# A change to a kernel

A Trainium2 kernel in Tile for eight cores. Each change is traced through the code before it is run; then its result is given, and at the end why.

## The inputs

From the reference program:

~~~python
kernel_name = 'mk_flamingo_gated_d1_seqx_r4_cf50c5'
~~~

The reference program's inputs, by name, type and shape, before any split over the cores:

~~~text
x: bfloat16 [8, 256, 512]
ctx_2048: bfloat16 [8, 256, 512]
g_xattn: bfloat16 [1]
g_ffn: bfloat16 [1]
L0_xattn_Wq: bfloat16 [512, 512]
L0_xattn_Wk: bfloat16 [128, 512]
L0_xattn_Wv: bfloat16 [128, 512]
L0_xattn_Wfc: bfloat16 [512, 512]
L0_xattn_bfc: bfloat16 [512]
L0_ffn_router_weight: bfloat16 [8, 512]
L0_ffn_sh_gate: bfloat16 [2048, 512]
L0_ffn_sh_up: bfloat16 [2048, 512]
L0_ffn_sh_down: bfloat16 [512, 2048]
L0_ffn_r_gate: bfloat16 [256, 512]
L0_ffn_r_up: bfloat16 [256, 512]
L0_ffn_r_down: bfloat16 [512, 256]
~~~

## The kernel

This version passes the check below.

~~~python
from concourse import mybir
from concourse.masks import make_identity
from concourse.replica_groups import get_cc_xor_peer_info
BF = mybir.dt.bfloat16
F32 = mybir.dt.float32
I32 = mybir.dt.int32
AF = mybir.ActivationFunctionType
OP = mybir.AluOpType
AX = mybir.AxisListType
ALL = ("core_a", "core_b", "hbm")
SHIFT, OFF = 0.28, (-64.0, 60.0)
PAD = 12
S_LO, S_HI = 1e-32, 1e34
def input_shard_spec():
    return {
        "x": (ALL, None, None),
        "ctx_2048": (ALL, None, None),
        "L0_xattn_Wfc": (ALL, None),
        "L0_ffn_sh_gate": (ALL, None),
        "L0_ffn_sh_up": (ALL, None),
        "L0_ffn_sh_down": (None, ALL),
        "L0_ffn_r_gate": (ALL, None),
        "L0_ffn_r_up": (ALL, None),
        "L0_ffn_r_down": (ALL, None),
    }
def kernel(tc, ins, outs):
    nc = tc.nc
    out = outs[0]
    from contextlib import ExitStack
    SP = mybir.EngineType.SP
    PE, ACT, DVE, POOL = mybir.EngineType.PE, mybir.EngineType.Activation, mybir.EngineType.DVE, mybir.EngineType.Pool
    with ExitStack() as ctx:
        cst = ctx.enter_context(tc.sbuf_pool(name="cst", bufs=1))
        wk = ctx.enter_context(tc.sbuf_pool(name="wk", bufs=2))
        ps = ctx.enter_context(tc.psum_pool(name="ps", bufs=1))
        def T(shape, dt, name):
            return cst.tile(shape, dt, name=name)
        def bank(tag, shape, dt=F32, bufs=1):
            return ps.tile(list(shape), dt, name=tag, tag=tag, bufs=bufs)
        SC = lambda shape=(128, 2, 512), dt=F32: bank("sc", shape, dt, bufs=2)
        GU = lambda shape=(128, 512), dt=F32: bank("gu", shape, dt, bufs=2)
        M = lambda shape=(128, 512), dt=F32: bank("m", shape, dt)
        DN = lambda shape=(128, 512), dt=F32: bank("dn", shape, dt)
        cs = lambda c: slice(c * 128, (c + 1) * 128)
        ctx.enter_context(tc.manual_schedule(engines={PE, ACT, DVE, POOL}))
        x_sb = T([128, 2, 512], BF, "x_sb")
        ctx_sb = T([128, 2, 512], BF, "ctx_sb")
        wk_sb = T([128, 512], BF, "wk_sb")
        wv_sb = T([128, 512], BF, "wv_sb")
        wq_sb = T([128, 4, 512], BF, "wq_sb")
        fc_sb = T([64, 512], BF, "fc_sb")
        g_sb = T([128, 2, 512], BF, "g_sb")
        u_sb = T([128, 2, 512], BF, "u_sb")
        d_sb = T([128, 4, 256], BF, "d_sb")
        rg_sb = T([32, 512], BF, "rg_sb")
        ru_sb = T([32, 512], BF, "ru_sb")
        rd_sb = T([64, 256], BF, "rd_sb")
        rt_sb = T([8, 512], BF, "rt_sb")
        bfc_sb = T([128, 512], BF, "bfc_sb")
        gx_sb = T([128, 2], BF, "gx_sb")
        xv = ins["x"][0].rearrange("(t p) d -> p t d", p=128)
        wqv = ins["L0_xattn_Wq"].rearrange("(b p) d -> p b d", p=128)
        gv = ins["L0_ffn_sh_gate"].rearrange("(b p) d -> p b d", p=128)
        uv = ins["L0_ffn_sh_up"].rearrange("(b p) d -> p b d", p=128)
        sp, aq = nc.sync.dma_start, nc.scalar.dma_start
        sp(out=x_sb[:, 0], in_=xv[:, 0])
        aq(out=wq_sb[:, 0:2], in_=wqv[:, 0:2])
        sp(out=wk_sb[:], in_=ins["L0_xattn_Wk"][:, :])
        aq(out=ctx_sb[:], in_=ins["ctx_2048"][0].rearrange("(t p) d -> p t d", p=128))
        sp(out=x_sb[:, 1], in_=xv[:, 1])
        sp(out=fc_sb[:], in_=ins["L0_xattn_Wfc"][:, :])
        sp(out=rg_sb[:], in_=ins["L0_ffn_r_gate"][:, :])
        sp(out=ru_sb[:], in_=ins["L0_ffn_r_up"][:, :])
        sp(out=g_sb[:, 0], in_=gv[:, 0])
        sp(out=u_sb[:, 0], in_=uv[:, 0])
        sp(out=wq_sb[:, 2:4], in_=wqv[:, 2:4])
        sp(out=wv_sb[:], in_=ins["L0_xattn_Wv"][:, :])
        sp(out=gx_sb[:, 0:1], in_=ins["g_xattn"][:].partition_broadcast(128))
        sp(out=gx_sb[:, 1:2], in_=ins["g_ffn"][:].partition_broadcast(128))
        sp(out=g_sb[:, 1], in_=gv[:, 1])
        sp(out=u_sb[:, 1], in_=uv[:, 1])
        sp(out=d_sb[:], in_=ins["L0_ffn_sh_down"].rearrange("(b p) d -> p b d", p=128))
        sp(out=rd_sb[:], in_=ins["L0_ffn_r_down"][:, :])
        sp(out=rt_sb[:], in_=ins["L0_ffn_router_weight"][:, :])
        sp(out=bfc_sb[:], in_=ins["L0_xattn_bfc"][:].partition_broadcast(128))
        wz = T([128, 512], BF, "wz")
        nc.vector.memset(wz[:].bitcast(F32), 0.0)
        mhalf = T([128, 1], F32, "mhalf")
        nc.vector.memset(mhalf[:], -0.5)
        warm = T([128, 1], F32, "warm")
        nc.scalar.activation(warm[:], mhalf[:], AF.Exp)
        ones = T([128, 128], BF, "ones")
        nc.gpsimd.memset(ones[:], 1.0)
        ident = T([128, 128], BF, "ident")
        make_identity(nc, ident[:])
        va = T([128, 2, 8, 17], BF, "va")
        nc.gpsimd.memset(va[:], 1.0)
        par = T([128, 2], F32, "par")
        for r in range(2):
            nc.vector.tensor_reduce(par[:, r:r + 1], ident[:].rearrange("p (j e) -> p j e", e=32)[:, :, 16 * r:16 * r + 16], axis=AX.XY, op=OP.add)
        qm, km = T([128, 1], BF, "qm"), T([128, 1], BF, "km")
        for m_, o in zip((qm, km), OFF):
            nc.vector.memset(m_[64:65, :], o)
        wqT = T([128, 4, 4, 128], BF, "wqT")
        wkT = T([128, 4, 128], BF, "wkT")
        wvT = T([128, 4, 128], BF, "wvT")
        V, A, G = nc.vector.tensor_copy, nc.scalar.copy, nc.gpsimd.tensor_copy
        sts = {}
        def ln_tile(name, n):
            st = T([128, 6 * n + 3], F32, name)
            nc.gpsimd.memset(st[:, 6 * n:6 * n + 2], 0.0)
            nc.gpsimd.memset(st[:, 6 * n + 2:6 * n + 3], 512 * 1e-5)
            sts[name] = st
        ln_tile("sta0", 1)
        ln_tile("sta1", 1)
        ln_tile("stb0", 2)
        ln_tile("stb1", 2)
        def ln_rest(st):
            mv = wk.tile([128, 2], F32, name="mv")
            nc.vector.bn_aggr(mv[:], st[:])
            rs = wk.tile([128, 1], F32, name="rs")
            nc.gpsimd.tensor_tensor(rs[:], mv[:, 1:2], mhalf[:], op=OP.pow)
            return mv, rs
        def ln_apply(src, mv, rs, mid=None):
            xc = wk.tile([128, 512], BF, name="xc")
            nc.vector.tensor_scalar(xc[:], src, mv[:, 0:1], None, op0=OP.subtract)
            if mid is not None:
                mid()
            xn = wk.tile([128, 512], BF, name="xn")
            nc.vector.tensor_scalar(xn[:], xc[:], rs[:], None, op0=OP.mult)
            return xn
        ctxT = T([128, 4, 256], BF, "ctxT")
        xnT = T([128, 2, 4, 128], BF, "xnT")
        kT = T([128, 2, 256], BF, "kT")
        qT = T([128, 2, 512], BF, "qT")
        def wq_T(b, pt):
            for c in range(4):
                nc.tensor.transpose(pt[:, c, :], wq_sb[:, b, cs(c)], ident[:])
        def wq_cp(b, pt, cp):
            cp(wqT[:, :, :, 32 * b:32 * b + 32].rearrange("p c h (g d) -> p c g h d", d=16),
               pt[:].rearrange("p c (g h d) -> p c g h d", g=2, d=16))
        def T4(pt, src, cols=4):
            for c in range(cols):
                nc.tensor.transpose(pt[:, c, :], src[:, cs(c)], ident[:])
        LO, HI, FULL = slice(0, 64), slice(64, 128), slice(0, 128)
        def q_mm(t, rr, pq, hhs=range(4)):
            for hh in hhs:
                for c in range(4):
                    nc.tensor.matmul(pq[rr, cs(hh % (pq.shape[1] // 128))], wqT[:, c, hh, rr], xnT[:, t, c, :], start=(c == 0), stop=(c == 3))
        def q_cp(t, rr, pq, cp, c=slice(0, 512)):
            cp(qT[rr, t, c], pq[rr, c] if pq.shape[1] == 512 else pq[rr, :])
        def k_mm(pk, kt):
            for c in range(4):
                nc.tensor.matmul(pk[:, cs(kt)], wkT[:, c, :], ctxT[:, c, cs(kt)], start=(c == 0), stop=(c == 3))
        def k_cp(pk, r, kt):
            nc.vector.tensor_scalar(kT[:, r, cs(kt)], pk[:, cs(kt)], par[:, r:r + 1], None, op0=OP.mult)
        def heat(tile_, n):
            for _ in range(n):
                nc.tensor.matmul(tile_, ones[:], wz[:, 0:tile_.shape[-1]], start=True, stop=True)
        P = [T([128, 2, 2, 2, 4, 128], BF, f"P{s}") for s in range(2)]
        at = [T([128, 512], BF, f"at{t}") for t in range(2)]
        aT = [T([128, 4, 128], BF, f"aT{t}") for t in range(2)]
        den = T([128, 4, 16], F32, "den")
        def p2_tile(t, s, k, mT=None):
            kt, r2 = k // 2, k % 2
            sc = SC()
            for i in range(2):
                r = slice(64 * s + 32 * i, 64 * s + 32 * i + 32)
                nc.tensor.matmul(sc[:, i, :], kT[r, r2, cs(kt)], qT[r, t, :], start=True, stop=(mT is None))
                if mT is not None:
                    nc.tensor.matmul(sc[:, i, :], mT[0][r, r2, :], mT[1][r], start=False, stop=True)
            nc.scalar.activation(P[s][:, kt, r2].rearrange("p i h q -> p (i h q)"), sc[:].rearrange("p i n -> p (i n)"), AF.Exp,
                                 scale=0.25, bias=cb[:] if mT is None else 0.0)
        def quad(t, k):
            kt, r2 = k // 2, k % 2
            sc = [SC(), SC()]
            for s in range(2):
                for i in range(2):
                    r = slice(64 * s + 32 * i, 64 * s + 32 * i + 32)
                    nc.tensor.matmul(sc[s][:, i, :], kT[r, r2, cs(kt)], qT[r, t, :], start=True, stop=True)
            for s in range(2):
                nc.scalar.activation(P[s][:, kt, r2].rearrange("p i h q -> p (i h q)"), sc[s][:].rearrange("p i n -> p (i n)"), AF.Exp, scale=0.25, bias=cb[:])
        def av(t, s, pool=None):
            po = (pool or M)([128, 16, 17])
            for kt, r2 in ((0, 0), (0, 1), (1, 0), (1, 1)):
                for i in range(2):
                    for hh in range(4):
                        j = 2 * i + r2
                        nc.tensor.matmul(po[:, 4 * j + hh, :], P[s][:, kt, r2, i, hh, :], va[:, kt, 4 * s + j, :],
                                         start=(kt == 0 and j == 0 and hh == 0), stop=(kt == 1 and j == 3 and hh == 3))
            rc = den[:, 2 * t + s, :].rearrange("p (h o) -> p h o", o=1)
            nc.vector.reciprocal(rc, po[:, :, 16:17])
            nc.vector.tensor_tensor(at[t][:, s * 256:(s + 1) * 256].rearrange("p (h d) -> p h d", d=16),
                                    po[:, :, 0:16], rc.broadcast_to([128, 16, 16]), op=OP.mult)
        def at_T(t, s, pool, cp):
            pa = pool([128, 2, 128], BF)
            T4(pa, at[t][:, s * 256:(s + 1) * 256], 2)
            cp(aT[t][:, 2 * s:2 * s + 2, :], pa[:])
        pA = T([128, 512], BF, "pA")
        pB = T([128, 1024], BF, "pB")
        pC = T([128, 1024], BF, "pC")
        pD = T([128, 1152], BF, "pD")
        aA = T([128, 8, 512], BF, "aA")
        aB = T([128, 8, 1024], BF, "aB")
        aC = T([128, 8, 1024], BF, "aC")
        aD = T([128, 8, 1152], BF, "aD")
        rtT = T([128, 4, 8], BF, "rtT")
        def tr(groups, cps, pool=None):
            pt = (pool or GU)([128, sum(n * len(srcs) for _, srcs, n in groups)], BF)
            o = 0
            for _, srcs, n in groups:
                for sap in srcs:
                    nc.tensor.transpose(pt[:, o:o + n], sap, ident[0:n, 0:n])
                    o += n
            o = 0
            for (dst, srcs, n), cp in zip(groups, cps):
                if cp is not None:
                    cp(dst, pt[:, o:o + n * len(srcs)])
                o += n * len(srcs)
        def send(a, p):
            with tc.collective(replica_groups=[list(range(8))], shared_outs=[a[:]], sems=1) as cc:
                inc = cc.remote_dma_broadcast_einops(a[:], p[:], remote_sem=cc.sems[0], repeat="R p f -> S p R f")
                cc.wait_inc(cc.sems[0], inc, acquire=[a[:]])
        bufs = [(aA, pA), (aB, pB), (aC, pC), (aD, pD)]
        wide = ExitStack()
        cc = wide.enter_context(tc.collective(replica_groups=[list(range(8))], shared_outs=[a[:] for a, _ in bufs], sems=len(bufs)))
        def put(i):
            a, p = bufs[i]
            inc = cc.remote_dma_broadcast_einops(a[:], p[:], remote_sem=cc.sems[i], repeat="R p f -> S p R f")
            assert inc == 16
        def take(i):
            cc.wait_inc(cc.sems[i], 16, acquire=[bufs[i][0][:]])
        C4 = lambda t_: [t_[:, cs(c)] for c in range(4)]
        cv = lambda a, o, c, n: a[:, :, o:o + c * n].rearrange("p r (c n) -> p r c n", c=c)
        fcw = cv(aA, 0, 4, 64)
        rgw, ruw = cv(aA, 256, 4, 32), cv(aA, 384, 4, 32)
        gw = [cv(aB, 0, 4, 128), cv(aC, 0, 4, 128)]
        uw = [cv(aB, 512, 4, 128), cv(aC, 512, 4, 128)]
        dw = aD[:, :, 0:1024]
        rdw = cv(aD, 1024, 2, 64)
        rgp = T([128, 2, 4, 128], BF, "rgp")
        rup = T([128, 2, 4, 128], BF, "rup")
        x1 = T([128, 2, 512], F32, "x1")
        xn2T = T([128, 2, 4, 128], BF, "xn2T")
        tg = T([128, 2], F32, "tg")
        tgh = T([128, 1], F32, "tgh")
        bt = T([128, 512], F32, "bt")
        xb = T([128, 2, 512], F32, "xb")
        def fc_mm(t, s, pf):
            for h in range(2):
                for c in (2 * s, 2 * s + 1):
                    nc.tensor.matmul(pf[h][:], aT[t][:, c, :], fcw[:, 4 * h:4 * h + 4, c, :], start=(c == 0), stop=(c == 3))
        def chain1(t, pf):
            st = sts[f"stb{t}"]
            hc = [slice(256 * h, 256 * h + 256) for h in range(2)]
            for h in range(2):
                nc.vector.scalar_tensor_tensor(x1[:, t, hc[h]], pf[h][:].rearrange("p r n -> p (r n)"), tg[:, 0:1], xb[:, t, hc[h]], op0=OP.mult, op1=OP.add)
            for h in range(2):
                nc.vector.bn_stats(st[:, 6 * h:6 * h + 6], x1[:, t, hc[h]])
            return ln_rest(st)
        def chain2(t, ln, mid=None):
            return ln_apply(x1[:, t, :], *ln, mid)
        def chain3(t, xn2, pool, cp=V):
            pa = pool([128, 4, 128], BF)
            T4(pa, xn2)
            cp(xn2T[:, t], pa[:])
        ys = [T([128, 8, 512], BF, f"ys{t}") for t in range(2)]
        CUTS = [(0, 128), (128, 256), (256, 384), (384, 448), (448, 512)]
        yh = [T([128, 8, 256], BF, f"yh{i}") for i in range(2)]
        hs = [[T([128, 2, 128], BF, f"h{t}{k}") for k in range(9)] for t in range(2)]
        cw = [T([128, 1], F32, f"cw{t}") for t in range(2)]
        rhs = lambda t, c: xn2T[:, t, c, :]
        def router(t):
            pl = M([128, 8])
            for c in range(4):
                nc.tensor.matmul(pl[:], rhs(t, c), rtT[:, c, :], start=(c == 0), stop=(c == 3))
            top = wk.tile([128, 8], F32, name="top")
            nc.vector.max(top[:], pl[:])
            nt = wk.tile([128, 1], F32, name="nt")
            nc.vector.tensor_scalar(nt[:], top[:, 0:1], -1.0, None, op0=OP.mult)
            e2 = wk.tile([128, 2], F32, name="e2")
            sm = wk.tile([128, 1], F32, name="sm")
            nc.scalar.activation(e2[:], top[:, 0:2], AF.Exp, bias=nt[:], accum_out=sm[:])
            def rest():
                rs = wk.tile([128, 1], F32, name="rsm")
                nc.vector.reciprocal(rs[:], sm[:])
                w2 = wk.tile([128, 2], F32, name="w2")
                nc.vector.tensor_scalar(w2[:], e2[:], rs[:], None, op0=OP.mult)
                nc.vector.tensor_reduce(cw[t][:], w2[:], axis=AX.X, op=OP.add)
                nc.vector.tensor_tensor(cw[t][:], cw[t][:], tgh[:], op=OP.mult)
            return rest
        def gu(t, k, pg, mid=None, early=False):
            if k == 0:
                ws = [lambda c, w=w, q=q: w[:, q, c, :] for w in (rgp, rup) for q in range(2)]
            else:
                b, rp = (k - 1) // 4, (k - 1) % 4
                ws = [lambda c, w=w[b], r=2 * rp + i: w[:, r, c, :] for w in (gw, uw) for i in range(2)]
            th = wk.tile([128, 2, 128], F32, name="th", bufs=3)
            for n, w in enumerate(ws):
                if n == 2:
                    if early:
                        nc.scalar.activation(th[:], pg[:, 0:2, :], AF.Tanh, scale=0.5)
                    if mid is not None:
                        mid()
                for c in range(4):
                    nc.tensor.matmul(pg[:, n, :], w(c), rhs(t, c), start=(c == 0), stop=(c == 3))
            if not early:
                nc.scalar.activation(th[:], pg[:, 0:2, :], AF.Tanh, scale=0.5)
            return th, pg
        def gu2(t, k, st):
            th, pg = st
            a = wk.tile([128, 2, 128], F32, name="sa", bufs=3)
            nc.vector.scalar_tensor_tensor(a[:], th[:], 1.0, pg[:, 0:2, :], op0=OP.add, op1=OP.mult)
            nc.vector.tensor_tensor(hs[t][k][:], a[:], pg[:, 2:4, :], op=OP.mult)
        x1r = [T([128, 512], F32, f"x1r{t}") for t in range(2)]
        def dn_r(t, pd):
            for q in range(2):
                nc.tensor.matmul(pd[:], hs[t][0][:, q, :], rdw[:, :, q, :], start=(q == 0), stop=(q == 1))
        def dn_e(t, pd):
            nc.vector.scalar_tensor_tensor(x1r[t][:], pd[:].rearrange("p r n -> p (r n)"), cw[t][:], x1[:, t, :], op0=OP.mult, op1=OP.add)
        def dn_s(t, k, pd):
            b, rp = (k - 1) // 4, (k - 1) % 4
            for i in range(2):
                nc.tensor.matmul(pd[:], hs[t][k][:, i, :], dw[:, 2 * rp + i, b * 512:(b + 1) * 512],
                                 start=(k == 1 and i == 0), stop=(k == 8 and i == 1))
        def dn_h(k, cut, pd):
            b, rp = (k - 1) // 4, (k - 1) % 4
            for i in range(2):
                nc.tensor.matmul(pd[:], hs[1][k][:, i, :], dw[:, 2 * rp + i, b * 512 + cut[0]:b * 512 + cut[1]],
                                 start=(k == 1 and i == 0), stop=(k == 8 and i == 1))
        def y_h(i, pd):
            b, e = CUTS[i]
            y = T([128, e - b], BF, f"yo{i}")
            nc.vector.scalar_tensor_tensor(y[:], pd[:], tgh[:], x1r[1][:, b:e], op0=OP.mult, op1=OP.add)
            return y
        def end_h(ysrc):
            n = len(CUTS)
            with tc.collective(replica_groups=[list(range(8))], shared_outs=[y[:] for y in yh], sems=n) as cc:
                for arm in tc.SwitchCoreId([POOL], n=128):
                    rank = arm.logical % 8
                    peer = get_cc_xor_peer_info(arm.logical, rank, node_id_4=arm.node_id_4)
                    for i, (b, e) in enumerate(CUTS):
                        o = b % 256
                        cc.remote_dma(yh[b // 256][:, rank, o:o + e - b], ysrc[i][:], remote_sem=cc.sems[i], pid=peer.peer_pid,
                                      routing_id=peer.peer_routing_id, dma_engine_mask=peer.peer_dma_mask)
                    if rank == 0:
                        inc = sum(bin(get_cc_xor_peer_info(arm.logical + r, r, node_id_4=arm.node_id_4).peer_dma_mask).count("1")
                                  for r in range(8))
                        for i, (b, e) in enumerate(CUTS):
                            cc.wait_inc(cc.sems[i], inc, acquire=[yh[b // 256][:]])
            for arm in tc.SwitchCoreId([SP], n=128):
                if arm.logical % 8 == 0:
                    for i in range(2):
                        nc.sync.dma_start(out=out[:, 128:256, i * 256:(i + 1) * 256].rearrange("r p d -> p r d"), in_=yh[i][:])
        def end(t, pd):
            y = T([128, 512], BF, f"y{t}")
            nc.vector.scalar_tensor_tensor(y[:], pd[:], tgh[:], x1r[t][:], op0=OP.mult, op1=OP.add)
            send(ys[t], y)
            nc.sync.dma_start(out=out[:, t * 128:(t + 1) * 128, :].rearrange("r p d -> p r d"), in_=ys[t][:])
        G4 = (128, 4, 128)
        B4 = ([128, 4, 128], BF)
        hot = DN()
        heat(hot[:], 7)
        nc.vector.bn_stats(sts["sta0"][:, 0:6], x_sb[:, 0, :])
        ln0 = ln_rest(sts["sta0"])
        q0, q1 = GU(*B4), GU(*B4)
        wq_T(0, q0)
        wq_T(1, q1)
        wq_cp(1, q1, A)
        xn = ln_apply(x_sb[:, 0, :], *ln0)
        wq_cp(0, q0, V)
        px = M(*B4)
        T4(px, xn)
        V(xnT[:, 0], px[:])
        pc = SC(*B4)
        T4(pc, ctx_sb[:, 0])
        A(ctxT[:, :, cs(0)], pc[:])
        pw = DN(*B4)
        T4(pw, wk_sb)
        V(wkT[:], pw[:])
        pqa, pqb = GU((128, 256)), M((128, 256))
        q_mm(0, LO, pqa, (0, 1))
        nc.vector.tensor_reduce(qm[LO, :], pqa[LO, :], axis=AX.X, op=OP.max, apply_absolute_value=True)
        q_cp(0, LO, pqa, A, slice(0, 256))
        pk = DN((128, 256))
        k_mm(pk, 0)
        nc.vector.tensor_reduce(km[LO, :], pk[LO, 0:128], axis=AX.X, op=OP.max, apply_absolute_value=True)
        k_cp(pk, 0, 0)
        q_mm(0, LO, pqb, (2, 3))
        q_cp(0, LO, pqb, A, slice(256, 512))
        pcb = SC((128, 1))
        nc.tensor.matmul(pcb[:], qm[0:65, :].broadcast_to([65, 128]), km[0:65, :], start=True, stop=True)
        cb = T([128, 1], F32, "cb")
        nc.vector.tensor_scalar(cb[:], pcb[:], -SHIFT / 16, 0.0, op0=OP.mult, op1=OP.min)
        k_cp(pk, 1, 0)
        pc = SC(*B4)
        T4(pc, ctx_sb[:, 1])
        V(ctxT[:, :, cs(1)], pc[:])
        q2, q3 = GU(*B4), GU(*B4)
        wq_T(2, q2)
        wq_cp(2, q2, V)
        p2_tile(0, 0, 0)
        wq_T(3, q3)
        wq_cp(3, q3, V)
        k_mm(pk, 1)
        p2_tile(0, 0, 1)
        nc.scalar.activation(tg[:], gx_sb[:], AF.Tanh)
        k_cp(pk, 0, 1)
        k_cp(pk, 1, 1)
        nc.vector.bn_stats(sts["sta1"][:, 0:6], x_sb[:, 1, :])
        pq = GU()
        q_mm(0, HI, pq, (0, 1))
        p2_tile(0, 0, 2)
        ln1 = ln_rest(sts["sta1"])
        q_mm(0, HI, pq, (2, 3))
        q_cp(0, HI, pq, V)
        p2_tile(0, 0, 3)
        xn = ln_apply(x_sb[:, 1, :], *ln1)
        ptA = M((128, 512), BF)
        tr([(pA[:, 0:256], C4(fc_sb), 64), (pA[:, 256:512], C4(rg_sb) + C4(ru_sb), 32)], [None, None], lambda *a: ptA)
        V(pA[:], ptA[:])
        put(0)
        nc.gpsimd.tensor_scalar(tgh[:], tg[:, 1:2], 0.5, None, op0=OP.mult)
        nc.gpsimd.tensor_scalar(bt[:], bfc_sb[:], tg[:, 0:1], None, op0=OP.mult)
        nc.gpsimd.tensor_tensor(xb[:, 0, :], x_sb[:, 0, :], bt[:], op=OP.add)
        p2_tile(0, 1, 0)
        pt = GU(*B4)
        T4(pt, wv_sb)
        V(wvT[:], pt[:])
        px = DN(*B4)
        T4(px, xn)
        V(xnT[:, 1], px[:])
        p2_tile(0, 1, 1)
        pv = GU([128, 2, 128])
        for kt in range(2):
            for c in range(4):
                nc.tensor.matmul(pv[:, kt, :], ctxT[:, c, cs(kt)], wvT[:, c, :], start=(c == 0), stop=(c == 3))
        V(va[:, :, :, 0:16], pv[:].rearrange("p k (g d) -> p k g d", d=16))
        p2_tile(0, 1, 2)
        ptb = M([128, 1024], BF)
        tr([(pB[:], C4(g_sb[:, 0]) + C4(u_sb[:, 0]), 128)], [V], lambda *a: ptb)
        take(0)
        put(1)
        p2_tile(0, 1, 3)
        av(0, 0, DN)
        av(0, 1, GU)
        for q in range(2):
            nc.gpsimd.tensor_copy(rgp[:, q].rearrange("p c (r n) -> p r c n", r=4), rgw[:, 4 * q:4 * q + 4])
            nc.gpsimd.tensor_copy(rup[:, q].rearrange("p c (r n) -> p r c n", r=4), ruw[:, 4 * q:4 * q + 4])
        at_T(0, 0, M, A)
        pq = GU()
        q_mm(1, FULL, pq, (0, 1))
        q_cp(1, FULL, pq, A, slice(0, 256))
        pf0 = DN((128, 4, 64)), M((128, 4, 64))
        at_T(0, 1, GU, V)
        fc_mm(0, 0, pf0)
        fc_mm(0, 1, pf0)
        q_mm(1, FULL, pq, (2, 3))
        q_cp(1, FULL, pq, A, slice(256, 512))
        ln = chain1(0, pf0)
        ptc = GU([128, 1024], BF)
        tr([(pC[:], C4(g_sb[:, 1]) + C4(u_sb[:, 1]), 128)], [None], lambda *a: ptc)
        quad(1, 0)
        ptd = GU([128, 1024], BF)
        tr([(pD[:, 0:1024], [d_sb[:, o, cs(b)] for b in range(2) for o in range(4)], 128)], [None], lambda *a: ptd)
        pte = M([128, 160], BF)
        tr([(pD[:, 1024:1152], [rd_sb[:, cs(c)] for c in range(2)], 64), (rtT[:].rearrange("p c n -> p (c n)"), C4(rt_sb), 8)], [None, None], lambda *a: pte)
        xn2 = chain2(0, ln)
        V(pC[:], ptc[:])
        put(2)
        chain3(0, xn2, DN)
        quad(1, 1)
        V(pD[:, 0:1024], ptd[:])
        V(pD[:, 1024:1152], pte[:, 0:128])
        V(rtT[:].rearrange("p c n -> p (c n)"), pte[:, 128:160])
        put(3)
        nc.gpsimd.tensor_tensor(xb[:, 1, :], x_sb[:, 1, :], bt[:], op=OP.add)
        for y in yh:
            nc.gpsimd.memset(y[:].bitcast(F32), 0.0)
        take(1)
        take(2)
        s0 = gu(0, 0, GU(G4))
        rest0 = router(0)
        s1 = gu(0, 1, GU(G4), lambda: quad(1, 2))
        gu2(0, 0, s0)
        rest0()
        s0 = gu(0, 2, M(G4))
        gu2(0, 1, s1)
        s1 = gu(0, 3, DN(G4), lambda: quad(1, 3))
        gu2(0, 2, s0)
        s0 = gu(0, 4, GU(G4))
        gu2(0, 3, s1)
        s1 = gu(0, 5, GU(G4), lambda: (av(1, 0), av(1, 1, SC)), True)
        gu2(0, 4, s0)
        at_T(1, 0, M, A)
        s0 = gu(0, 6, SC(G4), lambda: at_T(1, 1, SC, A))
        gu2(0, 5, s1)
        mm = T([128, 2], F32, "mm")
        nc.vector.tensor_reduce(mm[:, 0:1], den[:], axis=AX.XY, op=OP.max)
        nc.vector.tensor_reduce(mm[:, 1:2], den[:], axis=AX.XY, op=OP.min)
        pf1 = M((128, 4, 64)), DN((128, 4, 64))
        fc_mm(1, 0, pf1)
        fc_mm(1, 1, pf1)
        s1 = gu(0, 7, SC(G4))
        ln = chain1(1, pf1)
        b0 = T([128, 1], F32, "b0")
        bad = T([128, 1], BF, "bad")
        flag = T([1, 1], I32, "flag")
        def verdict():
            nc.vector.tensor_scalar(b0[:], mm[:, 0:1], 1.0 / S_LO, None, op0=OP.is_gt)
            nc.vector.scalar_tensor_tensor(bad[:], mm[:, 1:2], 1.0 / S_HI, b0[:], op0=OP.is_lt, op1=OP.add)
        xn2 = chain2(1, ln, verdict)
        take(3)
        wide.close()
        s2 = gu(0, 8, GU(G4))
        pd0 = DN()
        dn_s(0, 1, pd0)
        pb = GU([1, 1])
        nc.tensor.matmul(pb[:], bad[:], ones[:, 0:1], start=True, stop=True)
        V(flag[:], pb[:])
        chain3(1, xn2, M, A)
        pr = GU((128, 8, 64))
        dn_r(0, pr)
        gu2(0, 6, s0)
        gu2(0, 7, s1)
        gu2(0, 8, s2)
        dn_e(0, pr)
        s0 = gu(1, 1, SC(G4))
        gu2(1, 1, s0)
        fv = nc.values_load(flag[0:1, 0:1], min_val=0, max_val=256)
        s0 = gu(1, 2, SC(G4))
        gu2(1, 2, s0)
        for k in range(2, 9):
            dn_s(0, k, pd0)
        with tc.If(fv > 0):
            Mp = T([128, 4, 128], BF, "Mp")
            nc.vector.memset(Mp[:].bitcast(F32), 0.0)
            mTs = T([128, 4, 128], BF, "mTs")
            on = T([128, 2, 128], BF, "on")
            for r2 in range(2):
                sel = wk.tile([128, 1], F32, name="sel")
                nc.vector.tensor_reduce(sel[:], ident[:].rearrange("p (j e) -> p j e", e=32)[:, :, 2 * r2:2 * r2 + 2], axis=AX.XY, op=OP.add)
                nc.vector.tensor_scalar(on[:, r2, :], ones[:], sel[:], None, op0=OP.mult)
            for t in range(2):
                for s in range(2):
                    for i in range(2):
                        for r2 in range(2):
                            r = slice(64 * s + 32 * i, 64 * s + 32 * i + 32)
                            o = 64 * s + 32 * i + 2 * r2
                            sc = SC((128, 4, 256))
                            for hh in range(4):
                                nc.tensor.matmul(sc[:, hh, :], qT[r, t, cs(hh)], kT[r, r2, :], start=True, stop=True)
                            mx = wk.tile([128, 4], F32, name="mx")
                            nc.vector.tensor_reduce(mx[:], sc[:], axis=AX.X, op=OP.max, negate=True)
                            V(Mp[:, :, o], mx[:])
                            nc.vector.tensor_tensor(Mp[:, :, o + 1], mx[:], Mp[:, :, o], op=OP.subtract)
                    pm = M([128, 4, 128], BF)
                    for hh in range(4):
                        nc.tensor.transpose(pm[:, hh, :], Mp[:, hh, :], ident[:])
                    V(mTs[:], pm[:])
                    for k in range(4):
                        p2_tile(t, s, k, (on, mTs))
                    av(t, s)
                    at_T(t, s, GU, V)
                pf = GU((128, 4, 64)), GU((128, 4, 64))
                fc_mm(t, 0, pf)
                fc_mm(t, 1, pf)
                chain3(t, chain2(t, chain1(t, pf)), M)
            router(0)()
            for k in range(9):
                gu2(0, k, gu(0, k, GU(G4)))
            pr = GU((128, 8, 64))
            dn_r(0, pr)
            dn_e(0, pr)
            for k in range(1, 9):
                dn_s(0, k, pd0)
            for k in (1, 2):
                gu2(1, k, gu(1, k, GU(G4)))
            heat(GU()[:], PAD)
        rest1 = router(1)
        s0 = gu(1, 3, SC(G4))
        end(0, pd0)
        rest1()
        s1 = gu(1, 0, GU(G4))
        gu2(1, 3, s0)
        s0 = gu(1, 4, SC(G4))
        gu2(1, 0, s1)
        s1 = gu(1, 5, GU(G4))
        gu2(1, 4, s0)
        s0 = gu(1, 6, SC(G4))
        gu2(1, 5, s1)
        s1 = gu(1, 7, GU(G4))
        gu2(1, 6, s0)
        pr = M((128, 8, 64))
        dn_r(1, pr)
        dn_e(1, pr)
        s0 = gu(1, 8, SC(G4))
        gu2(1, 7, s1)
        pds = [pool((128, cut[1] - cut[0])) for cut, pool in zip(CUTS, (DN, M))]
        for k in range(1, 8):
            dn_h(k, CUTS[0], pds[0])
        gu2(1, 8, s0)
        for k in range(1, 6):
            dn_h(k, CUTS[1], pds[1])
        dn_h(8, CUTS[0], pds[0])
        for k in range(6, 9):
            dn_h(k, CUTS[1], pds[1])
        ysrc = [y_h(0, pds[0]), y_h(1, pds[1])]
        for i, pool in ((2, GU), (3, GU), (4, SC)):
            pd = pool((128, CUTS[i][1] - CUTS[i][0]))
            for k in range(1, 9):
                dn_h(k, CUTS[i], pd)
            ysrc.append(y_h(i, pd))
        end_h(ysrc)
~~~

## The check

Each version is built for the chip and then run in the instruction-level simulator with its race detector on. The run must end, and the outputs must be finite and agree with the reference within bounds. A version can fail by a data race, a semaphore race, a deadlock, NaN or inf, wrong values, a read of memory that it has not written, or a refusal by the build. The simulator fills memory that was never written with NaN and refuses most reads of bytes that still belong to an earlier tile. Tile gives a tile its slot at its first write; tiles of one tag take their slots in the order in which the code first writes them, while other ready work may be reordered; a deadlock over slots is found when the kernel is built.

## Change 1, to the kernel above

~~~diff
--- before.py
+++ after.py
@@ -171,6 +171,10 @@
                     nc.tensor.matmul(sc[:, i, :], mT[0][r, r2, :], mT[1][r], start=False, stop=True)
             nc.scalar.activation(P[s][:, kt, r2].rearrange("p i h q -> p (i h q)"), sc[:].rearrange("p i n -> p (i n)"), AF.Exp,
                                  scale=0.25, bias=cb[:] if mT is None else 0.0)
+        def p2_half(sc, h):
+            for i in range(2):
+                nc.tensor.matmul(sc[:, h, i * 256:(i + 1) * 256], kT[32 * i:32 * i + 32, 0, cs(0)], qT[32 * i:32 * i + 32, 0, h * 256:(h + 1) * 256], start=True, stop=True)
+            nc.scalar.activation(P[0][:, 0, 0, :, 2 * h:2 * h + 2].rearrange("p i h q -> p i (h q)"), sc[:, h].rearrange("p (i n) -> p i n", i=2), AF.Exp, scale=0.25, bias=cb[:])
         def quad(t, k):
             kt, r2 = k // 2, k % 2
             sc = [SC(), SC()]
@@ -388,18 +392,20 @@
         k_cp(pk, 0, 0)
         q_mm(0, LO, pqb, (2, 3))
         q_cp(0, LO, pqb, A, slice(256, 512))
-        pcb = SC((128, 1))
+        pcb = GU((128, 1))
         nc.tensor.matmul(pcb[:], qm[0:65, :].broadcast_to([65, 128]), km[0:65, :], start=True, stop=True)
         cb = T([128, 1], F32, "cb")
         nc.vector.tensor_scalar(cb[:], pcb[:], -SHIFT / 16, 0.0, op0=OP.mult, op1=OP.min)
         k_cp(pk, 1, 0)
         pc = SC(*B4)
+        sc0 = SC()
+        p2_half(sc0, 0)
         T4(pc, ctx_sb[:, 1])
         V(ctxT[:, :, cs(1)], pc[:])
+        p2_half(sc0, 1)
         q2, q3 = GU(*B4), GU(*B4)
         wq_T(2, q2)
         wq_cp(2, q2, V)
-        p2_tile(0, 0, 0)
         wq_T(3, q3)
         wq_cp(3, q3, V)
         k_mm(pk, 1)
~~~

### Trace

1. The diff, hunk by hunk.
 - New helper `p2_half(sc, h)`: two matmuls into `sc[:, h, i*256:(i+1)*256]`, reading `kT` and `qT` on partitions 32i..32i+31, then one Exp into `P[0][:, 0, 0, :, 2h:2h+2]`.
 - `pcb` moves from tag `sc` to tag `gu`.
 - `sc0 = SC()` is added. `p2_half(sc0, 0)` goes before `T4(pc, ...)` and `p2_half(sc0, 1)` after the ctxT copy. `p2_tile(0, 0, 0)` goes.

2. Shapes of the Exp. `P[0]` is [128, 2, 2, 2, 4, 128]. The output slice is [128, 2, 2, 128], and (h q) merges to 256 because h steps 128. The input `sc[:, h]` is 512 columns split as 2×256. For h=1 the columns of `qT` are 256..511, which are heads 2 and 3, matching `2 * h:2 * h + 2`. Both sides are [128, 2, 256]. The four quarters cover the same region that the removed tile wrote.

3. Who writes the operands? `k_cp(pk, 0, 0)` fills `kT[:, 0, 0:128]` earlier. `q_cp(0, LO, pqa, A, slice(0, 256))` and the pqb copy fill `qT[LO, 0]` in full before either half. `cb` is written on DVE before the Exp is traced. No read comes early.

4. Tag `gu`: q0, q1, pqa, then pcb, q2, q3. With two slots, pcb follows q0 or q1, whose readers `wq_cp(0, q0, V)` and `wq_cp(1, q1, A)` are earlier on DVE and ACT. q2 and q3 need pqa and pcb back; pqa is released by the qm reduce and the ACT copy, pcb by the `cb` line on DVE. All of these precede `wq_T(2, q2)` in their queues. No cycle.

5. Tag `sc`: `pc` is created before `sc0`, yet `sc0` is written first. Could this deadlock? Slots go by first write: ctx-0 pc, then sc0 in the other slot, then ctx-1 pc in the slot that `A(ctxT[:, :, cs(0)], pc[:])` releases. ACT reaches that copy long before. The next `p2_tile(0, 0, 1)` waits for sc0's second Exp or for the ctxT copy, both already queued. This closes without a cycle.

6. Banks of the new matmuls. `SC()` is [128, 2, 512] fp32, 4096 bytes per partition, two banks; index 1 selects the bank. For h=0:
 - i=0: `kT[0:32]`, `qT[0:32]`, output columns 0..255 of bank 0.
 - i=1: `kT[32:64]`, `qT[32:64]`, output columns 256..511 of the same bank 0.
 For h=1 the same pair goes to bank 1. K is 32, so i=0 sits in row tile 0 and i=1 in row tile 32, over the same 128 output partitions. The removed tile wrote `sc[:, i, :]`, where each row tile had its own bank.

7. Does anything order the two writes? The Trainium skill's page "TensorE: Matmul & The Clock Gate" states that matmuls in different row groups run concurrently, about 4 ns apart. Thus 256 columns of each stream together. The PSUM page states that different row tiles cannot access one bank at the same time, that software must synchronise them, and that such a pair raises a collision at four or more fp32 columns. Tile gives two TensorE instructions queue order only, with no semaphore between different row tiles. Within `p2_half` there is no instruction between i=0 and i=1. The conflict follows directly, twice.

8. Could the `start=True` of i=1 damage i=0's data? It clears written-bits over the bank, not data, and nothing accumulates there, so arithmetic alone would be right.

9. Exp of half 0 against the matmuls of half 1: bank 0 against bank 1, different banks. The same-tile tracking covers the Exp against its own matmuls.

10. Weighing. Operands, slots and shapes hold. The fault is the pair of 32-row matmuls from row tiles 0 and 32 sharing one bank with only queue order between them, met at the first `p2_half` on any schedule, since PE order is fixed by hand. The forecast is a PSUM bank conflict; the remaining doubt is whether the detector reports two writes of one engine.

Verdict before the run: it fails with a data race (chance of passing: 14 in 100).

### Result

The version failed with a data race.

~~~text
concourse.bass_interp.WorkerRaceCondition: Worker process crashed during simulation: 1 (exit code 1), 2 (exit code 1), 3 (exit code 1), 4 (exit code 1), 5 (exit code 1), 6 (exit code 1), 7 (exit code 1), 8 (exit code 1)
Worker 1 raised bass_rust.PsumBankConflict: PSUM bank conflict (core 0): PE WRITE(sc_315) and the earlier PE WRITE(sc_315) both use PSUM bank 6, partitions 0-31, and nothing orders them: the earlier instruction is PE instruction #98 and engine PE is only synchronized with PE instructions through #78. PSUM collision: two Tensor Engine matmuls from different row tiles (stationary operands at SBUF partitions 0 and 32, tiling mode 32x128) write the same PSUM bank quadrant (partitions 0-127 and 0-127) without ordering. The PE array runs different row tiles of one tiling mode concurrently; on trn2 t [cut]
Prior Instruction I-316 :  PE Matmult wait:S[Activation_88]>=4 out=[dt.float32@sc_315_set:[[1024, 128], [1, 256]]] in=[dt.bfloat16@qT_180_set:[[1024, 32], [1, 256]], dt.bfloat16@kT_179_set:[[512, 32], [1, 128]]] start_tensor_calc=True stop_tensor_calc=True tile_size=(32, 128) tile_position=(0, 0) ldweights=False  layer=timed_kernel
Current Instruction I-317 :  PE Matmult out=[dt.float32@sc_315_set+256:[[1024, 128], [1, 256]]] in=[dt.bfloat16@qT_180_set+32768:[[1024, 32], [1, 256]], dt.bfloat16@kT_179_set+16384:[[512, 32], [1, 128]]] start_tensor_calc=True stop_tensor_calc=True tile_size=(32, 128) tile_position=(32, 0) ldweights=False  update:S[PE_88]+=2 layer=timed_kernel
Prior Instruction Traceback:
File "kernel.py", line 402, in kernel
p2_half(sc0, 0)
File "kernel.py", line 176, in p2_half
nc.tensor.matmul(sc[:, h, i * 256:(i + 1) * 256], kT[32 * i:32 * i + 32, 0, cs(0)], qT[32 * i:32 * i + 32, 0, h * 256:(h + 1) * 256], start=True, stop=True)
~~~

## Trying a fix

Steps 6 and 7 found this: I-316 at tile_position (0, 0) and I-317 at (32, 0) both write bank 6 of sc_315, while PE is synchronized only through #78 and the first write is #98. Each row tile needs its own bank, so i must index the bank.

~~~diff
--- before.py
+++ after.py
@@ -174,6 +174,6 @@
         def p2_half(sc, h):
             for i in range(2):
-                nc.tensor.matmul(sc[:, h, i * 256:(i + 1) * 256], kT[32 * i:32 * i + 32, 0, cs(0)], qT[32 * i:32 * i + 32, 0, h * 256:(h + 1) * 256], start=True, stop=True)
-            nc.scalar.activation(P[0][:, 0, 0, :, 2 * h:2 * h + 2].rearrange("p i h q -> p i (h q)"), sc[:, h].rearrange("p (i n) -> p i n", i=2), AF.Exp, scale=0.25, bias=cb[:])
+                nc.tensor.matmul(sc[:, i, h * 256:(h + 1) * 256], kT[32 * i:32 * i + 32, 0, cs(0)], qT[32 * i:32 * i + 32, 0, h * 256:(h + 1) * 256], start=True, stop=True)
+            nc.scalar.activation(P[0][:, 0, 0, :, 2 * h:2 * h + 2].rearrange("p i h q -> p i (h q)"), sc[:, :, h * 256:(h + 1) * 256], AF.Exp, scale=0.25, bias=cb[:])
         def quad(t, k):
             kt, r2 = k // 2, k % 2
~~~

Row tile 0 now writes only bank 0 of sc0 and row tile 32 only bank 1, in both halves. The Exp reads [128, 2, 256], matching its output. The new risk is that half 1 writes the banks that the Exp of half 0 reads; Tile orders that pair by bank, and the Exp needs only work queued earlier, so no cycle arises. start=True clears bits, not data. A hidden fault over the moved pcb slot seems unlikely. Chance of passing: 90 in 100.

The patched version passed the check.

The run confirms that giving each row tile its own bank removes the conflict in both halves; the patched version was not run on a chip. The patch cures the fault and keeps the split and the `pcb` move. It gives up the overlap that step 9 allowed: half 1 now writes the banks that the Exp of half 0 reads, so its matmuls wait for that Exp. Restoring `p2_tile(0, 0, 0)` would separate the banks too, but lose the split.

## Why change 1 failed

The deciding rule is in the message and in the Trainium skill's PSUM page: different row tiles may not write one bank at the same time, and software must order them. Before the change, `sc[:, i, :]` in `p2_tile(0, 0, 0)` gave each row tile its own bank.

A chip would be harmed too: the PSUM page records error 1004 for such writes at four or more fp32 columns per matmul.

The trace in hindsight. Steps 6 and 7 decided it, and they hold. 256 + 256 fp32 columns are 2048 bytes, one bank, and the first index after the partitions picks the bank.

The doubt left in step 10, whether the detector reports two writes of one engine, is settled: it does. The second call had the same pair in the other bank. The failing run stopped before it, so that pair was never reported; the patched version separates it as well.

To carry over. When matmuls with stationary operands at different 32-partition starts write one PSUM tile, compute the bank and the 32-partition quadrants of each output: two row tiles in one bank and quadrant with only queue order between them can collide, even on disjoint columns.
